# A change to a kernel

A Trainium2 kernel in raw Bass. Each change is traced through the code before it is run; then its result is given, and at the end why.

## The inputs

From the reference program:

~~~python
kernel_name = 'mk_adaln_d1_jaxref_r4_ee35c0'
~~~

The reference program's inputs, by name, type and shape:

~~~text
L0_attn_x: float32 [2, 2048, 256]
L0_attn_Wq: float32 [256, 1024]
L0_attn_Wk: float32 [256, 1024]
L0_attn_Wv: float32 [256, 1024]
L0_attn_Wo: float32 [1024, 256]
L0_ffn_g1: float32 [256]
L0_ffn_g2: float32 [256]
L0_ffn_Wq: float32 [256, 256]
L0_ffn_Wkc: float32 [64, 256]
L0_ffn_Wvc: float32 [64, 256]
L0_ffn_Wo: float32 [256, 256]
L0_ffn_Wr: float32 [8, 256]
L0_ffn_expert_bias: float32 [8]
L0_ffn_sW1: float32 [256, 256]
L0_ffn_sW2: float32 [256, 256]
L0_ffn_sW3: float32 [256, 256]
L0_ffn_eW1: float32 [8, 256, 256]
L0_ffn_eW2: float32 [8, 256, 256]
L0_ffn_eW3: float32 [8, 256, 256]
L0_c: float32 [2, 256]
L0_wmod: float32 [256, 1536]
~~~

## The kernel

This version passes the check below. Parts that the changes do not touch are left out, as marked.

~~~python
from contextlib import ExitStack
import concourse.bass as bass
from concourse import mybir
ALU = mybir.AluOpType
ACT = mybir.ActivationFunctionType
AX = mybir.AxisListType
F32 = mybir.dt.float32
F32R = mybir.dt.float32r
BF16 = mybir.dt.bfloat16
P = 128
D = 256
KD = D // P
NB = 2
SEQ = 2048
TOK = NB * SEQ
# ... lines 16 to 21 stand in the diff
H1 = 16
DH = 64
# ... lines 24 to 29 stand in the diff
NE = 8
FF = 256
KF = FF // P
START = 1
def begin_counts(nc, sems):
    for s in sems:
        nc.tensor.sem_inc(s, START)
# ... lines 37 to 50 left out
def modulation_rows(nc, sems, block_name, ctx, A, rows, bc, plus_one):
    sb = lambda n, s, d: ctx.enter_context(nc.sbuf_tensor(block_name + n, s, d))
# ... lines 53 to 59 left out
    def load(sp):
        sp.dma_start(c_raw[:], A["cT"]).then_inc(s_in, 16)
        for j, row in enumerate(rows):
            sp.dma_start(wmod[:, :, j, :], A["wmod"][:, :, row, :]).then_inc(s_in, 16)
# ... lines 64 to 78 left out
    def vector(dve):
# ... lines 80 to 84 left out
        for j in range(len(rows)):
            for b in range(NB):
                dve.wait_ge(s_mm, n + 1)
                add = 1.0 if plus_one[j] else 0.0
                nc.vector.tensor_scalar(bc[:, j, b, :], ps[n % 2][:, 0:D], add, None, ALU.add).then_inc(s_out, 1)
                n += 1
    return load, scalar, tensor, vector, (s_out, n_of(rows))
def floor_gate(nc, dve, gate, size, s_g):
    nc.vector.tensor_scalar(size, gate, -1.0, 0.25, ALU.mult, ALU.max).then_inc(s_g, 1)
# ... lines 94 to 96 left out
    nc.vector.tensor_scalar(gate, gate, 0.0, 2.0, ALU.is_ge, ALU.mult).then_inc(s_g, 1)
    dve.wait_ge(s_g, 3)
    nc.vector.tensor_scalar(gate, gate, -1.0, None, ALU.add).then_inc(s_g, 1)
    dve.wait_ge(s_g, 4)
    nc.vector.tensor_tensor(gate, gate, size, ALU.mult).then_inc(s_g, 1)
def n_of(rows):
    return NB * len(rows)
def newton_rsqrt(nc, dve, root, var, scratch, wait, done):
    nc.vector.tensor_tensor(scratch, root, root, ALU.mult).then_inc(done, 1)
    wait(1)
    nc.vector.scalar_tensor_tensor(out=scratch, in0=var, scalar=-0.5, in1=scratch, op0=ALU.mult, op1=ALU.mult).then_inc(done, 1)
    wait(2)
    nc.vector.scalar_tensor_tensor(out=root, in0=scratch, scalar=1.5, in1=root, op0=ALU.add, op1=ALU.mult).then_inc(done, 1)
    wait(3)
def windowed_attention(nc, sems, A, x1):
    with ExitStack() as ctx:
        sb = lambda n, s, d: ctx.enter_context(nc.sbuf_tensor("wa_" + n, s, d))
        bank = lambda n: ctx.enter_context(nc.psum_tensor("wa_" + n, [P, 512], F32))
        wqkv = [sb(f"wqkv{s}", [P, KD, 3 * H1 * DH], F32R) for s in ("hi", "lo")]
        wo = [sb(f"wo{s}", [P, H1, D], F32R) for s in ("hi", "lo")]
        ident = sb("ident", [P, P], F32)
# ... lines 118 to 127 stand in the diff
                nc, sems, "wa0_", c2, A, (0, 1, 2), bc, (False, True, False))
            block = c2.enter_context(nc.Block())
            parts = [(raw[:, i * 1536:(i + 1) * 1536],
                      [w[:].rearrange("p k n -> p (k n)")[:, i * 1536:(i + 1) * 1536] for w in wqkv]) for i in range(4)]
            parts += [(raw_o[:, i * 2048:(i + 1) * 2048],
                       [w[:].rearrange("p h n -> p (h n)")[:, i * 2048:(i + 1) * 2048] for w in wo]) for i in range(2)]
            @block.sync
            def _(sp):
                load(sp)
                for i in range(4):
                    sp.dma_start(raw[:, i * 1536:(i + 1) * 1536],
                                 A["wqkv"].rearrange("p k n -> p (k n)")[:, i * 1536:(i + 1) * 1536]).then_inc(s_w, 16)
# ... lines 140 to 147 left out
            def _(act):
                mscalar(act)
                for i, (src, (hi, lo)) in enumerate(parts):
                    act.wait_ge(s_w, 16 * (i + 1 if i < 4 else 6 + 2 * (i - 4)))
                    nc.scalar.copy(hi, src).then_inc(s_hi, 1)
            @block.vector
            def _(dve):
# ... lines 155 to 158 left out
                for i, (src, (hi, lo)) in enumerate(parts):
                    dve.wait_ge(s_hi, i + 1)
                    nc.vector.tensor_tensor(lo, src, hi.bitcast(F32), ALU.subtract).then_inc(s_lo, 1)
# ... lines 162 to 165 left out
            def _(pool):
                nc.gpsimd.memset(ident[:], 0.0).then_inc(s_id, 1)
                nc.gpsimd.memset(mask[:], 0.0).then_inc(s_m, 1)
# ... lines 169 to 172 left out
                nc.gpsimd.affine_select(out=mask[:], in_=mask[:], compare_op=ALU.is_ge, fill=NEG, base=0,
                                        pattern=[[0, NC], [1, KW]], channel_multiplier=-1).then_inc(s_m, 1)
                pool.wait_ge(s_m, 2)
                nc.gpsimd.affine_select(out=mask[:], in_=mask[:], compare_op=ALU.is_ge, fill=NEG, base=WIN,
                                        pattern=[[0, NC], [-1, KW]], channel_multiplier=1).then_inc(s_m, 1)
                pool.wait_ge(s_m, 3)
                nc.gpsimd.memset(mask[:, 0, 0:WIN], NEG).then_inc(s_m, 1)
                pool.wait_ge(s_m, 4)
        xa = sb("xa", [P, CT, D], F32)
        xr = sb("xr", [P, CT, D], F32)
        stats = sb("stats", [P, CT, 6], F32)
# ... lines 184 to 201 stand in the diff
        b_s = [bank("b_s0"), bank("b_s1")]
        b_t, b_o = bank("b_t"), bank("b_o")
        b_wo = [bank("b_wo0"), bank("b_wo1")]
        names = ("nwt x xr bn ag var sd rs xn hm h hT hhi hlo vp vhi vlo vhalo s ttr exp rc pn t thi tlo pv ohi olo wo "
# ... lines 206 to 284 stand in the diff
                        need("rc", CT * i + t + 1, apart=True)
                        for hd in range(2):
# ... lines 287 to 294 stand in the diff
                n = CT * i + t
                need("ttr", n + 1)
                for hd in range(2):
                    p = prob[:, n % RING, hd, WIN:]
                    x = nc.scalar.activation(p, p, ACT.Exp, bias=nmax[:, n % RING, hd:hd + 1], scale=-1.0,
                                             accum_out=rsum[:, n % RING, hd:hd + 1])
                x.then_inc(S["exp"], 1)
            def t_hi(need, i, t):
                need("t", CT * i + t + 1)
                need("pv", 2 * i)
                for a, e, at in pt_places(t):
                    x = nc.scalar.copy(pT[0][:, :, at:at + e - a],
                                       b_t[:, 0:2 * KW].rearrange("p (h n) -> p h n", h=2)[:, :, a:e])
                x.then_inc(S["thi"], 1)
            def q_hi(need, i):
                need("pq", i + 1)
                need("s", CT * i)
                nc.scalar.copy(q_st[0:64, 0, :], b_q[0:64, :])
                nc.scalar.copy(q_st[0:64, 1, :], b_q[64:P, :]).then_inc(S["qhi"], 1)
# ... lines 314 to 363 stand in the diff
                nc.vector.memset(pT[w][:].bitcast(F32), 0.0).then_inc(S["init"], 1)
            dve.wait_ge(S["init"], INIT)
            def lo(out, psum, hi, sem=None):
                x = nc.vector.tensor_tensor(out, psum, hi.bitcast(F32), ALU.subtract)
                if sem:
                    x.then_inc(S[sem], 1)
            def ttr(need, i, t):
                n = CT * i + t
                need("s", n + 1)
# ... lines 373 to 379 stand in the diff
            def recip(need, i, t):
                n = CT * i + t
                need("exp", n + 1)
                nc.vector.reciprocal(rinv[:, n % RING, :], rsum[:, n % RING, :]).then_inc(S["rc"], 1)
            def t_lo(need, i, t):
                need("thi", CT * i + t + 1)
                pl = pt_places(t)
                for a, e, at in pl:
                    lo(pT[1][:, :, at:at + e - a], b_t[:, 0:2 * KW].rearrange("p (h n) -> p h n", h=2)[:, :, a:e],
                       pT[0][:, :, at:at + e - a], "tlo" if (a, e, at) == pl[-1] else None)
            def q_lo(need, i):
                need("qhi", i + 1)
                lo(q_st[64:P, 0, :], b_q[0:64, :], q_st[0:64, 0, :])
# ... lines 393 to 467 stand in the diff
            def project(out, col0, need):
                for n, (a, e) in enumerate(SPLIT3):
                    for k in range(KD):
                        x = nc.tensor.matmul(out, wqkv[a][:, k, col0:col0 + P], hT[e][:, k, :],
                                             start=(n == 0 and k == 0), stop=(n == 2 and k == KD - 1))
                return x
            def pq(need, i):
                need("qlo", i)
                project(b_q[:], P * i, need).then_inc(S["pq"], 1)
            def pk(need, i):
                need("klo", i)
                project(b_k[:], H1 * DH + P * i, need).then_inc(S["pk"], 1)
            def scores(need, i, t):
# ... lines 481 to 494 stand in the diff
                need("pn", n + 1)
                need("tlo", n, apart=True)
                for hd in range(2):
                    p = prob[:, n % RING, hd, :]
                    nc.tensor.transpose(b_t[:, KW * hd:KW * hd + WIN], p[0:WIN, 0:P], ident[0:WIN, 0:WIN])
                    x = nc.tensor.transpose(b_t[:, KW * hd + WIN:KW * hd + KW], p[:, P:], ident[:])
                x.then_inc(S["t"], 1)
            def pv(need, i, hd):
                need("tlo", CT * (i + 1))
# ... lines 504 to 515 stand in the diff
                        x = nc.tensor.matmul(b_wo[t // 2][:, D * (t % 2):D * (t % 2) + D], oT[a][:, hd, P * t:P * t + P],
                                             wo[e][:, 2 * i + hd, :], start=(first and t % 2 == 0),
# ... lines 518 to 576 stand in the diff
    loads = sum(len(src[0]) for src in sources)
    def load(sp):
        for drams, raw, hi, lo in sources:
            for dram, at in drams:
                sp.dma_start(at, dram).then_inc(s_w, 16)
    def scalar(act):
        act.wait_ge(s_w, 16 * loads)
        for drams, raw, hi, lo in sources:
            nc.scalar.copy(hi, raw).then_inc(s_hi, 1)
    def vector(dve):
        for i, (drams, raw, hi, lo) in enumerate(sources):
            dve.wait_ge(s_hi, i + 1)
            nc.vector.tensor_tensor(lo, raw, hi.bitcast(F32), ALU.subtract).then_inc(s_lo, 1)
    return load, scalar, vector
def make_ident(nc, pool, ident, s_id):
    nc.gpsimd.memset(ident[:], 0.0).then_inc(s_id, 1)
# ... lines 593 to 595 left out
def latent_attention(nc, sems, A, x1, x2):
    with ExitStack() as ctx:
        sb = lambda n, s, d: ctx.enter_context(nc.sbuf_tensor("la_" + n, s, d))
        wq = [sb(f"wq{s}", [P, KD, H2, P], F32R) for s in ("hi", "lo")]
        wk = [sb(f"wk{s}", [P, KD, P], F32R) for s in ("hi", "lo")]
        wv = [sb(f"wv{s}", [P, KD, D], F32R) for s in ("hi", "lo")]
        wo = [sb(f"wo{s}", [P, H2, D], F32R) for s in ("hi", "lo")]
        ident = sb("ident", [P, P], F32)
        bc = sb("bc", [P, 2, NB, D], F32)
        g1 = sb("g1", [P, D], F32)
        with ExitStack() as c2:
# ... lines 607 to 612 left out
            load, mscalar, mtensor, mvector, (s_bc, n_bc) = modulation_rows(
                nc, sems, "la0_", c2, A, (3, 4), bc, (False, True))
# ... lines 615 to 641 left out
        xa = sb("xa", [P, CT, D], F32)
# ... lines 643 to 645 left out
        rstd = sb("rstd", [P, CT], F32)
        var = sb("var", [P, CT], F32)
        newton = sb("newton", [P, CT], F32)
        rrms = sb("rrms", [P, CT], F32)
        ms = sb("ms", [P, CT], F32)
        nxT = [sb(f"nxT{s}", [P, KD, CH], F32R) for s in ("hi", "lo")]
        q_st = sb("q_st", [P, H2, SEQ], F32R)
        kk = [sb(f"k{s}", [P, SEQ], F32R) for s in ("hi", "lo")]
        v_st = sb("v_st", [P, KT, P], F32R)
        q_now = sb("q_now", [P, H2, P], F32R)
        prob = sb("prob", [P, H2, SEQ], F32)
# ... lines 657 to 662 left out
        pT = [sb(f"pT{s}", [P, KT, 2, P], F32R) for s in ("hi", "lo")]
        oT = [sb(f"oT{s}", [P, H2, P], F32R) for s in ("hi", "lo")]
        b_s = ctx.enter_context(nc.psum_tensor("la_b_s", [P, 4, 512], F32))
        b_t = [ctx.enter_context(nc.psum_tensor(f"la_b_t{i}", [P, 512], F32)) for i in range(2)]
        b_o = ctx.enter_context(nc.psum_tensor("la_b_o", [P, 512], F32))
# ... lines 668 to 672 left out
        S = {n: sems.take("la_" + n) for n in [*PREP, *TILE, "carrier"]}
# ... lines 674 to 683 left out
                        eng.sem_inc(S["carrier"], 1)
                with eng.Fori(0, NC) as c:
                    def need(name, n, apart=False):
                        g = b * NC + c
                        if name in PREP:
                            eng.wait_ge(S[name], START + g * PREP[name] + max(n, 0))
                        else:
                            eng.wait_ge(S[name], START + b * (NT * TILE[name]))
                        if apart or eng is nc.sync:
                            eng.sem_inc(S["carrier"], 1)
# ... lines 694 to 702 left out
                            eng.sem_inc(S["carrier"], 1)
# ... lines 704 to 734 left out
        def _(act):
# ... lines 736 to 753 left out
            def t_hi(need, m, h):
                for j in range(4):
                    need("t", 4 * m + j + 1)
                    need("pv", m // 2)
                    nc.scalar.copy(pT[0][:, 4 * j:4 * j + 4, h % 2, :],
                                   b_t[j % 2][:].rearrange("p (k n) -> p k n", k=4)).then_inc(S["thi"], 1)
            def o_hi(need, pair, k):
                need("pv", pair + 1)
                need("y", pair // 2)
                nc.scalar.copy(oT[0][:, 2 * k:2 * k + 2, :],
                               b_o[:, 0:2 * P].rearrange("p (h n) -> p h n", h=2)).then_inc(S["ohi"], 1)
# ... lines 765 to 790 left out
        def _(dve):
            def lo(out, psum, hi):
                return nc.vector.tensor_tensor(out, psum, hi.bitcast(F32), ALU.subtract)
# ... lines 794 to 801 left out
                nc.vector.tensor_scalar(var[:], mv[:, :, 1], EPS_LN, None, ALU.add).then_inc(S["var"], 1)
# ... lines 803 to 853 left out
            def t_lo(need, m, h):
                for j in range(4):
                    need("thi", 4 * m + j + 1)
                    lo(pT[1][:, 4 * j:4 * j + 4, h % 2, :], b_t[j % 2][:].rearrange("p (k n) -> p k n", k=4),
                       pT[0][:, 4 * j:4 * j + 4, h % 2, :]).then_inc(S["tlo"], 1)
            def o_lo(need, pair, k):
                need("ohi", pair + 1)
                lo(oT[1][:, 2 * k:2 * k + 2, :], b_o[:, 0:2 * P].rearrange("p (h n) -> p h n", h=2),
                   oT[0][:, 2 * k:2 * k + 2, :]).then_inc(S["olo"], 1)
# ... lines 863 to 885 left out
        def _(pe):
# ... lines 887 to 939 left out
            def pv(need, pair):
                need("tlo", 8 * pair + 8)
                need("olo", pair)
                for k in range(KT):
                    for w in range(2):
                        x = nc.tensor.matmul(b_o[:, 0:2 * P], v_st[:, k, :], pT[w][:, k, :, :].rearrange("p h n -> p (h n)"),
                                             start=(k == 0 and w == 0), stop=(k == KT - 1 and w == 1))
                x.then_inc(S["pv"], 1)
            def out_proj(need):
                need("olo", 0)
                need("res", -1)
                for h in range(H2):
                    for n, (a, e) in enumerate(SPLIT3):
                        x = nc.tensor.matmul(b_y[:, 0:D], oT[a][:, h, :], wo[e][:, h, :], start=(h == 0 and n == 0),
                                             stop=(h == H2 - 1 and n == 2))
                x.then_inc(S["y"], 1)
# ... lines 956 to 964 left out
            def drain(need, b):
                for m in range(H2):
                    if m % 2 == 0:
                        pv(need, (m - 4) // 2)
                    if m < 2:
                        transposes(need, m - 2, (m - 2) % H2, False)
                out_proj(need)
# ... lines 972 to 978 stand in the diff
        bc = sb("bc", [P, 1, NB, D], F32)
        gate_size = sb("gate_size", [P, NB, D], F32)
        ident = sb("ident", [P, P], F32)
        g2 = sb("g2", [P, D], F32)
        bias = sb("bias", [P, NE], F32)
        rank = sb("rank", [P, NE], F32)
        wr = [sb(f"wr{s}", [P, KD, P], F32R) for s in ("hi", "lo")]
        with ExitStack() as c2:
            raw = c2.enter_context(nc.sbuf_tensor("ex_raw", [P, KD * P], F32))
            s_id, s_in, s_g, s_rank = (sems.take("ex0_" + n) for n in ("id", "in", "g", "rank"))
            load, mscalar, mtensor, mvector, (s_bc, n_bc) = modulation_rows(nc, sems, "ex0_", c2, A, (5,), bc, (False,))
# ... lines 990 to 993 left out
            def _(sp):
                load(sp)
                wload(sp)
                sp.dma_start(g2[:], A["g2"].to_broadcast([P, D])).then_inc(s_in, 16)
                sp.dma_start(bias[:], A["bias"].to_broadcast([P, NE])).then_inc(s_in, 16)
# ... lines 999 to 1019 left out
        xfT = [sb(f"xfT{s}", [P, KD, TOK], F32R) for s in ("hi", "lo")]
        comb = sb("comb", [P, TT, NX], F32)
        with ExitStack() as c2:
            sb2 = lambda n, s, d: c2.enter_context(nc.sbuf_tensor("ro_" + n, s, d))
            xa = sb2("xa", [P, CT, D], F32)
# ... lines 1025 to 1028 left out
            newton = sb2("newton", [P, CT], F32)
# ... lines 1030 to 1037 left out
            PER = dict(sq=CT, ms=1, sd=1, rs=1, nwt=3, nr=CT, nx=CT, xT=KD, xhi=KD, xlo=KD, lg=1, lgc=1, lt=1, lb=1)
# ... lines 1039 to 1043 left out
            def chunks(eng, body):
                with eng.Fori(0, NG) as g:
                    def need(name, n, apart=False):
                        eng.wait_ge(S[name], START + g * PER[name] + max(n, 0))
                        if apart:
                            eng.sem_inc(S["carrier"], 1)
                    body(need, g)
            wide = lambda a: a.rearrange("p (t o) -> p t o", o=1).to_broadcast([P, TT, NE])
            @block.scalar
            def _(act):
                def body(need, g):
# ... lines 1055 to 1074 left out
            def _(pool):
                nc.gpsimd.memset(comb[:, :, NE:NX], 1.0).then_inc(S["one"], 1)
                def body(need, g):
                    for t in range(CT):
                        need("nr", t + 1, apart=True)
                        nc.gpsimd.tensor_tensor(xa[:, t, :], xa[:, t, :], g2[:], ALU.mult).then_inc(S["nx"], 1)
# ... lines 1081 to 1083 left out
            def _(dve):
                def body(need, g):
# ... lines 1086 to 1136 left out
            def _(pe):
                def body(need, g):
# ... lines 1139 to 1158 left out
        w13 = [[sb(f"w13_{i}{s}", [P, 2 * KD, FF], F32R) for s in ("hi", "lo")] for i in range(2)]
        w2 = [[sb(f"w2_{i}{s}", [P, KF, D], F32R) for s in ("hi", "lo")] for i in range(2)]
        act_f = sb("act_f", [P, KF, CH], F32)
        hid = sb("hid", [P, KF, CH], F32)
        hT = [[sb(f"hT_{i}{s}", [P, KF, CH], F32R) for s in ("hi", "lo")] for i in range(2)]
# ... lines 1164 to 1170 left out
        S = {n: sems.take("ex_" + n) for n in [*STEP, *LOAD, *LAST, "carrier"]}
# ... lines 1172 to 1175 left out
                def need(name, n, apart=False):
                    value = s * STEP[name] + n if name in STEP else order * LOAD[name] + n
                    if isinstance(value, int) and value <= 0:
                        return
                    eng.wait_ge(S[name], START + value)
                    if apart or eng is nc.sync:
                        eng.sem_inc(S["carrier"], 1)
# ... lines 1183 to 1214 left out
                sp.sem_inc(S["carrier"], 1)
                sp.dma_start(x_res[:], x1[:, bass.ds(g * CT, CT), :]).then_inc(S["xr"], 16)
                sp.wait_ge(S["fa"], START + g + 1)
                sp.sem_inc(S["carrier"], 1)
# ... lines 1219 to 1247 left out
        def _(dve):
# ... lines 1249 to 1258 left out
                    nc.vector.tensor_tensor(hid[:, f, :], b_u[f][:], act_f[:, f, :], ALU.mult).then_inc(S["hm"], 1)
            def last(need, w, number, g, par):
# ... lines 1261 to 1279 left out
        def _(pe):
# ... lines 1281 to 1292 left out
            def last(need, w, number, g, par):
# ... lines 1294 to 1327 left out
def program(nc, x, arrays, out):
    A = arrays
# ... lines 1330 to 1334 left out
    with nc.sbuf_tensor("x2_resident", [P, TOK // P, D], F32) as x2:
# ... lines 1336 to 1351 left out
~~~

## The check

Each version is built for the chip and then run in the instruction-level simulator with its race detector on. The run must end, and the outputs must be finite and agree with the reference within bounds. A version can fail by a data race, a semaphore race, a deadlock, NaN or inf, wrong values, a read of memory that it has not written, or a refusal by the build. The simulator fills memory that was never written with NaN and refuses most reads of bytes that still belong to an earlier tile.

## Change 1, to the kernel above

~~~diff
--- before.py
+++ after.py
@@ -16,6 +16,7 @@
 CH = 512
 CT = CH // P
 NC = SEQ // CH
+NG = NB * NC
 NT = SEQ // P
 EPS_LN = 1e-5
 EPS_RMS = 1e-6
@@ -24,6 +25,7 @@
 WIN = 64
 HP = H1 // 2
 KW = WIN + P
+SW = 2 * P
 NEG = -3.0e38
 H2 = 4
 KT = SEQ // P
@@ -118,10 +120,10 @@
         mask = sb("mask", [P, NC, KW], BF16)
         mask0 = sb("mask0", [P, KW], BF16)
         bc = sb("bc", [P, 3, NB, D], F32)
-        gate_abs = sb("gate_abs", [P, NB, D], F32)
         with ExitStack() as c2:
             raw = c2.enter_context(nc.sbuf_tensor("wa_raw", [P, KD * 3 * H1 * DH], F32))
             raw_o = c2.enter_context(nc.sbuf_tensor("wa_raw_o", [P, H1 * D], F32))
+            gate_abs = c2.enter_context(nc.sbuf_tensor("wa_gate_abs", [P, NB, D], F32))
             sem = lambda n: sems.take("wa0_" + n)
             s_w, s_hi, s_lo, s_id, s_m, s_g = (sem(n) for n in ("w", "hi", "lo", "id", "m", "g"))
             load, mscalar, mtensor, mvector, (s_bc, n_bc) = modulation_rows(
@@ -184,18 +186,19 @@
         mv = sb("mv", [P, CT, 2], F32)
         rstd = sb("rstd", [P, CT], F32)
         var = sb("var", [P, CT], F32)
+        gated = sb("gated", [P, 2, D], F32)
         newton = sb("newton", [P, CT], F32)
         hT = [sb(f"hT{s}", [P, KD, CH], F32R) for s in ("hi", "lo")]
         v_st = sb("v_st", [P, CT + 1, H1, P], F32R)
-        kk = [sb(f"k{s}", [P, 2, WIN + CH], F32R) for s in ("hi", "lo")]
-        k_halo = [sb(f"k_halo{s}", [P, HP, 2, WIN], F32R) for s in ("hi", "lo")]
+        kk = sb("kk", [P, 2, 2, CH - P + SW], F32R)
+        k_halo = sb("k_halo", [P, HP, 2, 2, WIN], F32R)
         q_st = sb("q_st", [P, 2, CH], F32R)
-        RING = 6
+        RING = CT
         prob = sb("prob", [P, RING, 2, 2 * P], F32)
         nmax = sb("nmax", [P, RING, 2], F32)
         rsum = sb("rsum", [P, RING, 2], F32)
         rinv = sb("rinv", [P, RING, 2], F32)
-        PTW = (CT + 1) * KW
+        PTW = (CT + 1) * SW
         pT = [sb(f"pT{s}", [P, 2, PTW], F32R) for s in ("hi", "lo")]
         oT = [sb(f"oT{s}", [P, 2, CH], F32R) for s in ("hi", "lo")]
         b_q, b_k = bank("b_q"), bank("b_k")
@@ -206,79 +209,91 @@
                  "pq pk qhi qlo khi klo kdup krest ksave mask res1 res2 out init carrier").split()
         S = {n: sems.take("wa_" + n) for n in names}
         PER = dict(x=16, xr=16, bn=CT, ag=CT, nwt=3, var=1, sd=1, rs=1, xn=CT, hm=CT, h=CT, hT=KD, hhi=KD, hlo=KD,
-                   vp=2 * CT, vhi=2 * CT, vlo=2 * CT, vhalo=16, s=HP * CT, ttr=HP * CT, exp=HP * CT, rc=HP * CT,
+                   vp=2 * CT, vhi=2 * CT, vlo=2 * CT, vhalo=32, s=HP * CT, ttr=HP * CT, exp=HP * CT, rc=HP * CT,
                    pn=HP * CT, t=HP * CT, thi=HP * CT, tlo=HP * CT, pv=2 * HP, ohi=2 * HP, olo=2 * HP, wo=2 * HP,
-                   pq=HP, pk=HP, qhi=HP, qlo=HP, khi=HP, klo=HP, kdup=64 * HP, krest=32 * HP, ksave=32 * HP,
-                   mask=1, res1=CT, res2=1, out=16)
+                   pq=HP, pk=HP, qhi=HP, qlo=HP, khi=HP, klo=HP, kdup=32 * HP, krest=16 * HP, ksave=16 * HP,
+                   mask=1, res1=CT, res2=CT, out=16)
         begin_counts(nc, [S[n] for n in PER])
         INIT = 8
         block = ctx.enter_context(nc.Block())
-        def chunks(eng, body):
-            with eng.Fori(0, NB) as b:
-                with eng.Fori(0, NC) as c:
-                    g = b * NC + c
-                    def need(name, n, apart=False):
-                        eng.wait_ge(S[name], START + g * PER[name] + max(n, 0))
-                        if apart or eng is nc.sync:
-                            eng.sem_inc(S["carrier"], 1)
-                    body(need, b, c, g)
+        def counts(eng, m, following):
+            def need(name, n, apart=False):
+                eng.wait_ge(S[name], START + m * PER[name] + (n if following else max(n, 0)))
+                if apart or eng is nc.sync:
+                    eng.sem_inc(S["carrier"], 1)
+            return need
+        def chunks(eng, first, body):
+            first(counts(eng, 0, False), 0)
+            with eng.Fori(0, NG) as g:
+                body(counts(eng, g, False), counts(eng, g + 1, True), g, (g + 1) & (NG - 1))
+        def of_batch(g, row):
+            b = (g >> (NC.bit_length() - 1)) & (NB - 1)
+            return bc[:, row, bass.ds(b, 1), :].rearrange("p o d -> p (o d)")
         def pt_places(t):
-            halo = 0 if t == 0 else KW * t + P
-            own = KW * CT + WIN if t == CT - 1 else KW * (t + 1)
+            halo = 0 if t == 0 else SW * t + P
+            own = SW * CT + P if t == CT - 1 else SW * (t + 1)
             if own == halo + WIN:
                 return [(0, KW, halo)]
             return [(0, WIN, halo), (WIN, KW, own)]
-        BLOCK_AT = [0] + [P * j for j in range(CT - 1)] + [CH - KW]
+        BLOCK_AT = [0] + [P * j for j in range(CT - 1)] + [CH - SW]
         @block.sync
         def _(sp):
-            def body(need, b, c, g):
-                def restore(i):
-                    for w in range(2):
-                        sp.dma_start(kk[w][:, :, 0:WIN].bitcast(F32), k_halo[w][:, i, :, :].bitcast(F32)).then_inc(S["krest"], 16)
-                need("hlo", 0)
-                need("h", 0)
-                need("hT", 0, apart=True)
-                sp.dma_start(xa[:], A["x"][:, bass.ds(g * CT, CT), :]).then_inc(S["x"], 16)
-                need("out", 0, apart=True)
+            def load_x(nxt, m):
+                nxt("hT", 0)
+                sp.dma_start(xa[:], A["x"][:, bass.ds(m * CT, CT), :]).then_inc(S["x"], 16)
+            def value_halo(nxt, half):
+                nxt("pv", 8 * half - 8)
+                nxt("vhalo", 16 * half)
+                sp.dma_start(v_st[WIN:P, 0, 8 * half:8 * half + 8, :].bitcast(F32),
+                             v_st[WIN:P, CT, 8 * half:8 * half + 8, :].bitcast(F32)).then_inc(S["vhalo"], 16)
+            def keys(need, i):
+                need("s", CT * i)
+                need("ksave", 16 * i)
+                sp.dma_start(kk[:, :, :, 0:WIN].bitcast(F32), k_halo[:, i, :, :, :].bitcast(F32)).then_inc(S["krest"], 16)
+                need("klo", i + 1)
+                sp.dma_start(kk[64:P, :, 0, WIN:WIN + CH].bitcast(F32), kk[0:64, :, 0, WIN:WIN + CH].bitcast(F32)).then_inc(S["kdup"], 16)
+                sp.dma_start(kk[0:64, :, 1, WIN:WIN + CH].bitcast(F32), kk[64:P, :, 1, WIN:WIN + CH].bitcast(F32)).then_inc(S["kdup"], 16)
+                need("kdup", 32 * (i + 1))
+                need("krest", 16 * (i + 1))
+                sp.dma_start(k_halo[:, i, :, :, :].bitcast(F32), kk[:, :, :, CH:CH + WIN].bitcast(F32)).then_inc(S["ksave"], 16)
+            def first(nxt, m):
+                load_x(nxt, m)
+                value_halo(nxt, 0)
+                value_halo(nxt, 1)
+                keys(nxt, 0)
+            def body(need, nxt, g, m):
+                load_x(nxt, m)
+                need("out", 0)
                 sp.dma_start(xr[:], A["x"][:, bass.ds(g * CT, CT), :]).then_inc(S["xr"], 16)
-                need("pv", 0)
-                sp.dma_start(v_st[WIN:P, 0, :, :].bitcast(F32), v_st[WIN:P, CT, :, :].bitcast(F32)).then_inc(S["vhalo"], 16)
-                for i in range(HP):
-                    need("s", CT * i)
-                    need("ksave", 32 * i)
-                    restore(i)
-                    need("khi", i + 1)
-                    sp.dma_start(kk[0][64:P, 0, WIN:].bitcast(F32), kk[0][0:64, 0, WIN:].bitcast(F32)).then_inc(S["kdup"], 16)
-                    sp.dma_start(kk[0][0:64, 1, WIN:].bitcast(F32), kk[0][64:P, 1, WIN:].bitcast(F32)).then_inc(S["kdup"], 16)
-                    need("klo", i + 1)
-                    sp.dma_start(kk[1][64:P, 0, WIN:].bitcast(F32), kk[1][0:64, 0, WIN:].bitcast(F32)).then_inc(S["kdup"], 16)
-                    sp.dma_start(kk[1][0:64, 1, WIN:].bitcast(F32), kk[1][64:P, 1, WIN:].bitcast(F32)).then_inc(S["kdup"], 16)
-                    need("kdup", 64 * (i + 1))
-                    need("krest", 32 * (i + 1))
-                    for w in range(2):
-                        sp.dma_start(k_halo[w][:, i, :, :].bitcast(F32), kk[w][:, :, CH:].bitcast(F32)).then_inc(S["ksave"], 16)
-                need("res2", 1, apart=True)
+                for i in range(1, HP):
+                    keys(need, i)
+                    if i == 6:
+                        value_halo(nxt, 0)
+                value_halo(nxt, 1)
+                keys(nxt, 0)
+                need("res2", CT)
                 sp.dma_start(x1[:, bass.ds(g * CT, CT), :], xr[:]).then_inc(S["out"], 16)
             sp.wait_ge(S["init"], INIT)
-            chunks(sp, body)
+            chunks(sp, first, body)
             sp.wait_ge(S["out"], START + 16 * NB * NC)
-            sp.wait_ge(S["ksave"], START + 32 * HP * NB * NC)
+            sp.wait_ge(S["ksave"], START + 16 * (HP * NB * NC + 1))
         @block.gpsimd
         def _(pool):
             nc.gpsimd.memset(v_st[:, CT, :, :].bitcast(F32), 0.0).then_inc(S["init"], 1)
             nc.gpsimd.memset(v_st[0:WIN, 0, :, :].bitcast(F32), 0.0).then_inc(S["init"], 1)
-            for w in range(2):
-                nc.gpsimd.memset(k_halo[w][:].bitcast(F32), 0.0).then_inc(S["init"], 1)
+            nc.gpsimd.memset(k_halo[:].bitcast(F32), 0.0).then_inc(S["init"], 1)
+            nc.gpsimd.memset(kk[:, :, :, WIN + CH:].bitcast(F32), 0.0).then_inc(S["init"], 1)
             nc.gpsimd.memset(prob[:, :, :, 0:WIN], 0.0).then_inc(S["init"], 1)
             nc.gpsimd.memset(mask0[:], 0.0).then_inc(S["init"], 1)
-            def body(need, b, c, g):
+            def modulate(nxt, m, t):
+                nxt("xn", t + 1, apart=True)
+                nc.gpsimd.tensor_tensor(xa[:, t, :], xa[:, t, :], of_batch(m, 1), ALU.mult).then_inc(S["hm"], 1)
+                nxt("hm", t + 1, apart=True)
+                nc.gpsimd.tensor_tensor(xa[:, t, :], xa[:, t, :], of_batch(m, 0), ALU.add).then_inc(S["h"], 1)
+            def first(nxt, m):
                 for t in range(CT):
-                    need("xn", t + 1, apart=True)
-                    nc.gpsimd.tensor_tensor(xa[:, t, :], xa[:, t, :], bc[:, 1, bass.ds(b, 1), :].rearrange("p o d -> p (o d)"),
-                                            ALU.mult).then_inc(S["hm"], 1)
-                    need("hm", t + 1, apart=True)
-                    nc.gpsimd.tensor_tensor(xa[:, t, :], xa[:, t, :], bc[:, 0, bass.ds(b, 1), :].rearrange("p o d -> p (o d)"),
-                                            ALU.add).then_inc(S["h"], 1)
+                    modulate(nxt, m, t)
+            def body(need, nxt, g, m):
                 for i in range(HP):
                     for t in range(CT):
                         r = (CT * i + t) % RING
@@ -287,8 +302,11 @@
                             p = prob[:, r, hd, WIN:]
                             x = nc.gpsimd.tensor_scalar(p, p, rinv[:, r, hd:hd + 1], 1.0, ALU.mult, ALU.mult)
                         x.then_inc(S["pn"], 1)
+                    if i in (4, 5):
+                        modulate(nxt, m, 2 * (i - 4))
+                        modulate(nxt, m, 2 * (i - 4) + 1)
             pool.wait_ge(S["init"], INIT)
-            chunks(pool, body)
+            chunks(pool, first, body)
         @block.scalar
         def _(act):
             def exp(need, i, t):
@@ -314,50 +332,77 @@
             def k_hi(need, i):
                 need("pk", i + 1)
                 need("s", CT * i)
-                need("ksave", 32 * i)
-                nc.scalar.copy(kk[0][0:64, 0, WIN:], b_k[0:64, :])
-                nc.scalar.copy(kk[0][64:P, 1, WIN:], b_k[64:P, :]).then_inc(S["khi"], 1)
+                need("ksave", 16 * i)
+                nc.scalar.copy(kk[0:64, 0, 0, WIN:WIN + CH], b_k[0:64, :])
+                nc.scalar.copy(kk[64:P, 0, 1, WIN:WIN + CH], b_k[64:P, :]).then_inc(S["khi"], 1)
             def o_hi(need, i, hd):
                 need("pv", 2 * i + hd + 1)
                 need("wo", 2 * (i - 1) + hd + 1)
                 nc.scalar.copy(oT[0][:, hd, :], b_o[:]).then_inc(S["ohi"], 1)
-            def body(need, b, c, g):
-                need("var", 1)
+            def root(nxt):
+                nxt("var", 1)
                 nc.scalar.activation(rstd[:], var[:], ACT.Sqrt).then_inc(S["sd"], 1)
+            def h_hi(nxt, k):
+                nxt("hT", k + 1)
+                nc.scalar.copy(hT[0][:, k, :], (b_k, b_q)[k][:]).then_inc(S["hhi"], 1)
+            def v_hi(nxt, n):
+                half, t = n // CT, n % CT
+                nxt("vp", n + 1)
+                nxt("vhalo", 16 * (half + 1))
+                nc.scalar.copy(v_st[:, t + 1, 8 * half:8 * half + 8, 0:DH],
+                               (b_q, b_k)[n % 2][:].rearrange("p (h n) -> p h n", h=8)).then_inc(S["vhi"], 1)
+            def first(nxt, m):
+                root(nxt)
                 for k in range(KD):
-                    need("hT", k + 1)
-                    nc.scalar.copy(hT[0][:, k, :], (b_q, b_k)[k][:]).then_inc(S["hhi"], 1)
+                    h_hi(nxt, k)
                 for n in range(2 * CT):
-                    t, half = n // 2, n % 2
-                    need("vp", n + 1)
-                    need("vhalo", 16)
-                    nc.scalar.copy(v_st[:, t + 1, 8 * half:8 * half + 8, 0:DH],
-                                   (b_q, b_k)[half][:].rearrange("p (h n) -> p h n", h=8)).then_inc(S["vhi"], 1)
-                q_hi(need, 0)
-                k_hi(need, 0)
+                    v_hi(nxt, n)
+                k_hi(nxt, 0)
+                q_hi(nxt, 0)
+            def body(need, nxt, g, m):
                 for i in range(HP + 1):
                     now, last = i < HP, i > 0
+                    if last:
+                        t_hi(need, i - 1, 0)
+                        t_hi(need, i - 1, 1)
+                    if i == HP:
+                        v_hi(nxt, 0)
+                        v_hi(nxt, 1)
+                    if last:
+                        t_hi(need, i - 1, 2)
                     if now:
                         exp(need, i, 0)
                         exp(need, i, 1)
-                    if last:
-                        t_hi(need, i - 1, 0)
+                    if i == HP:
+                        v_hi(nxt, 2)
+                    if last:
+                        t_hi(need, i - 1, 3)
                     if now:
                         exp(need, i, 2)
-                    if last:
-                        t_hi(need, i - 1, 1)
+                    if i + 1 < HP:
+                        k_hi(need, i + 1)
+                    if i + 1 == HP:
+                        h_hi(nxt, 0)
                     if now:
                         exp(need, i, 3)
+                    if last:
+                        o_hi(need, i - 1, 0)
                     if i + 1 < HP:
                         q_hi(need, i + 1)
-                        k_hi(need, i + 1)
-                    if last:
-                        t_hi(need, i - 1, 2)
-                        t_hi(need, i - 1, 3)
-                        o_hi(need, i - 1, 0)
+                    if i + 1 == HP:
+                        h_hi(nxt, 1)
+                    if i == 2:
+                        root(nxt)
+                    if i == HP:
+                        v_hi(nxt, 3)
+                    if last:
                         o_hi(need, i - 1, 1)
+                for n in range(CT, 2 * CT):
+                    v_hi(nxt, n)
+                k_hi(nxt, 0)
+                q_hi(nxt, 0)
             act.wait_ge(S["init"], INIT)
-            chunks(act, body)
+            chunks(act, first, body)
         @block.vector
         def _(dve):
             for w in range(2):
@@ -373,7 +418,7 @@
                 need("t", n - RING + 1, apart=True)
                 m = mask0[:] if t == 0 else mask[:, 1, :]
                 for hd in range(2):
-                    x = nc.vector.tensor_tensor_reduce(prob[:, n % RING, hd, WIN:], b_s[t % 2][:, KW * hd:KW * hd + KW], m,
+                    x = nc.vector.tensor_tensor_reduce(prob[:, n % RING, hd, WIN:], b_s[t % 2][:, SW * hd:SW * hd + KW], m,
                                                        -float(DH) ** -0.5, 3.4e38, ALU.add, ALU.min,
                                                        nmax[:, n % RING, hd:hd + 1])
                 x.then_inc(S["ttr"], 1)
@@ -393,75 +438,114 @@
                 lo(q_st[64:P, 1, :], b_q[64:P, :], q_st[0:64, 1, :], "qlo")
             def k_lo(need, i):
                 need("khi", i + 1)
-                lo(kk[1][0:64, 0, WIN:], b_k[0:64, :], kk[0][0:64, 0, WIN:])
-                lo(kk[1][64:P, 1, WIN:], b_k[64:P, :], kk[0][64:P, 1, WIN:], "klo")
+                lo(kk[0:64, 1, 0, WIN:WIN + CH], b_k[0:64, :], kk[0:64, 0, 0, WIN:WIN + CH])
+                lo(kk[64:P, 1, 1, WIN:WIN + CH], b_k[64:P, :], kk[64:P, 0, 1, WIN:WIN + CH], "klo")
             def o_lo(need, i, hd):
                 need("ohi", 2 * i + hd + 1)
                 lo(oT[1][:, hd, :], b_o[:], oT[0][:, hd, :], "olo")
-            def body(need, b, c, g):
-                need("x", 16)
-                need("ttr", 0)
-                nc.vector.tensor_copy(mask0[:], mask[:, bass.ds(c, 1), :].rearrange("p o d -> p (o d)")).then_inc(S["mask"], 1)
+            def moments(nxt):
+                nxt("x", 16)
                 for t in range(CT):
                     nc.vector.bn_stats(stats[:, t, :], xa[:, t, :]).then_inc(S["bn"], 1)
+            def variances(nxt):
                 for t in range(CT):
-                    need("bn", t + 1, apart=True)
+                    nxt("bn", t + 1, apart=True)
                     nc.vector.bn_aggr(mv[:, t, :], stats[:, t, :]).then_inc(S["ag"], 1)
-                need("ag", CT)
+                nxt("ag", CT)
                 nc.vector.tensor_scalar(var[:], mv[:, :, 1], EPS_LN, None, ALU.add).then_inc(S["var"], 1)
-                need("sd", 1)
+            def inverse_roots(nxt):
+                nxt("sd", 1)
                 nc.vector.reciprocal(rstd[:], rstd[:]).then_inc(S["rs"], 1)
-                need("rs", 1)
-                newton_rsqrt(nc, dve, rstd[:], var[:], newton[:], lambda k: need("nwt", k), S["nwt"])
+                nxt("rs", 1)
+                newton_rsqrt(nc, dve, rstd[:], var[:], newton[:], lambda k: nxt("nwt", k), S["nwt"])
+            def normalise(nxt):
                 for t in range(CT):
                     nc.vector.tensor_scalar(xa[:, t, :], xa[:, t, :], mv[:, t, 0:1], rstd[:, t:t + 1],
                                             ALU.subtract, ALU.mult).then_inc(S["xn"], 1)
+            def h_lo(nxt, k):
+                nxt("hhi", k + 1)
+                lo(hT[1][:, k, :], (b_k, b_q)[k][:], hT[0][:, k, :], "hlo")
+            def v_lo(nxt, n):
+                half, t = n // CT, n % CT
+                nxt("vhi", n + 1)
+                lo(v_st[:, t + 1, 8 * half:8 * half + 8, DH:P], (b_q, b_k)[n % 2][:].rearrange("p (h n) -> p h n", h=8),
+                   v_st[:, t + 1, 8 * half:8 * half + 8, 0:DH], "vlo")
+            def first(nxt, m):
+                moments(nxt)
+                variances(nxt)
+                inverse_roots(nxt)
+                normalise(nxt)
                 for k in range(KD):
-                    need("hhi", k + 1)
-                    lo(hT[1][:, k, :], (b_q, b_k)[k][:], hT[0][:, k, :], "hlo")
+                    h_lo(nxt, k)
                 for n in range(2 * CT):
-                    t, half = n // 2, n % 2
-                    need("vhi", n + 1)
-                    lo(v_st[:, t + 1, 8 * half:8 * half + 8, DH:P], (b_q, b_k)[half][:].rearrange("p (h n) -> p h n", h=8),
-                       v_st[:, t + 1, 8 * half:8 * half + 8, 0:DH], "vlo")
+                    v_lo(nxt, n)
+                k_lo(nxt, 0)
+                q_lo(nxt, 0)
+            def body(need, nxt, g, m):
+                need("ttr", 0)
+                nc.vector.tensor_copy(mask0[:], mask[:, bass.ds(g & (NC - 1), 1), :].rearrange("p o d -> p (o d)")).then_inc(S["mask"], 1)
                 need("mask", 1)
-                q_lo(need, 0)
-                k_lo(need, 0)
                 for i in range(HP + 1):
                     now, last = i < HP, i > 0
+                    if last:
+                        t_lo(need, i - 1, 0)
+                        t_lo(need, i - 1, 1)
+                    if i == HP:
+                        v_lo(nxt, 0)
+                        v_lo(nxt, 1)
                     if now:
                         ttr(need, i, 0)
                         ttr(need, i, 1)
+                    if last:
+                        t_lo(need, i - 1, 2)
+                    if i == HP:
+                        v_lo(nxt, 2)
+                    if now:
                         recip(need, i, 0)
                         ttr(need, i, 2)
-                    if last:
-                        t_lo(need, i - 1, 0)
+                        recip(need, i, 1)
+                    if last:
+                        t_lo(need, i - 1, 3)
                     if now:
-                        recip(need, i, 1)
                         ttr(need, i, 3)
-                    if last:
-                        t_lo(need, i - 1, 1)
+                    if i + 1 < HP:
+                        k_lo(need, i + 1)
+                    if i + 1 == HP:
+                        h_lo(nxt, 0)
                     if now:
                         recip(need, i, 2)
-                    if i + 1 < HP:
-                        q_lo(need, i + 1)
+                    if last:
+                        o_lo(need, i - 1, 0)
                     if now:
                         recip(need, i, 3)
                     if i + 1 < HP:
-                        k_lo(need, i + 1)
-                    if last:
-                        t_lo(need, i - 1, 2)
-                        t_lo(need, i - 1, 3)
-                        o_lo(need, i - 1, 0)
+                        q_lo(need, i + 1)
+                    if i + 1 == HP:
+                        h_lo(nxt, 1)
+                    if i == HP:
+                        v_lo(nxt, 3)
+                    if i == 1:
+                        moments(nxt)
+                    if i == 2:
+                        variances(nxt)
+                    if i == 3:
+                        inverse_roots(nxt)
+                        normalise(nxt)
+                    if last:
                         o_lo(need, i - 1, 1)
+                for n in range(CT, 2 * CT):
+                    v_lo(nxt, n)
+                k_lo(nxt, 0)
+                q_lo(nxt, 0)
                 need("wo", 2 * HP)
                 need("xr", 16)
                 for t in range(CT):
-                    nc.vector.tensor_tensor(xa[:, t, :], b_wo[t // 2][:, D * (t % 2):D * (t % 2) + D],
-                                            bc[:, 2, bass.ds(b, 1), :].rearrange("p o d -> p (o d)"), ALU.mult).then_inc(S["res1"], 1)
-                need("res1", CT)
-                nc.vector.tensor_tensor(xr[:], xr[:], xa[:], ALU.add).then_inc(S["res2"], 1)
-            chunks(dve, body)
+                    need("res2", t - 1)
+                    nc.vector.tensor_tensor(gated[:, t % 2, :], b_wo[t // 2][:, D * (t % 2):D * (t % 2) + D],
+                                            of_batch(g, 2), ALU.mult).then_inc(S["res1"], 1)
+                    need("res1", t + 1)
+                    nc.vector.tensor_tensor(xr[:, t, :], xr[:, t, :], gated[:, t % 2, :], ALU.add).then_inc(S["res2"], 1)
+            chunks(dve, first, body)
         @block.tensor
         def _(pe):
             SPLIT3 = ((0, 0), (0, 1), (1, 0))
@@ -481,14 +565,14 @@
                 n = CT * i + t
                 if t == 0:
                     need("qlo", i + 1)
-                    need("kdup", 64 * (i + 1))
-                    need("krest", 32 * (i + 1))
+                    need("kdup", 32 * (i + 1))
+                    need("krest", 16 * (i + 1))
                     need("klo", i + 1)
                 need("ttr", n - 1)
                 for hd in range(2):
                     for w in range(2):
-                        x = nc.tensor.matmul(b_s[t % 2][:, KW * hd:KW * hd + KW], q_st[:, hd, P * t:P * t + P],
-                                             kk[w][:, hd, P * t:P * t + KW], start=(w == 0), stop=(w == 1))
+                        x = nc.tensor.matmul(b_s[t % 2][:, SW * hd:SW * hd + SW], q_st[:, hd, P * t:P * t + P],
+                                             kk[:, w, hd, P * t:P * t + SW], start=(w == 0), stop=(w == 1))
                 x.then_inc(S["s"], 1)
             def transposes(need, i, t):
                 n = CT * i + t
@@ -504,12 +588,14 @@
                 need("olo", 2 * i + hd)
                 for j in range(CT + 1):
                     for w in range(2):
-                        x = nc.tensor.matmul(b_o[:, BLOCK_AT[j]:BLOCK_AT[j] + KW], v_st[:, j, 2 * i + hd, :],
-                                             pT[w][:, hd, KW * j:KW * j + KW], start=(j == 0 and w == 0),
+                        x = nc.tensor.matmul(b_o[:, BLOCK_AT[j]:BLOCK_AT[j] + SW], v_st[:, j, 2 * i + hd, :],
+                                             pT[w][:, hd, SW * j:SW * j + SW], start=(j == 0 and w == 0),
                                              stop=(j == CT and w == 1), skip_group_check=True)
                 x.then_inc(S["pv"], 1)
             def out_proj(need, i, hd, ts):
                 need("olo", 2 * i + hd + 1)
+                if i == 0 and hd == 0:
+                    need("res2", 0)
                 for t in ts:
                     for n, (a, e) in enumerate(SPLIT3):
                         first = i == 0 and hd == 0 and n == 0
@@ -518,59 +604,85 @@
                                              stop=(i == HP - 1 and hd == 1 and n == 2), skip_group_check=True)
                 if ts[-1] == CT - 1:
                     x.then_inc(S["wo"], 1)
-            def body(need, b, c, g):
+            def h_transposes(nxt, k):
+                nxt("h", CT)
+                nxt("klo", 0)
+                nxt("qlo", 0)
+                for t in range(CT):
+                    x = nc.tensor.transpose((b_k, b_q)[k][:, P * t:P * t + P], xa[:, t, P * k:P * k + P], ident[:])
+                x.then_inc(S["hT"], 1)
+            def values(nxt, n):
+                half, t = n // CT, n % CT
+                nxt("hlo", KD)
+                nxt("vlo", n - 1)
+                for x_part, (a, e) in enumerate(SPLIT3):
+                    for k in range(KD):
+                        x = nc.tensor.matmul((b_q, b_k)[n % 2][:], hT[a][:, k, P * t:P * t + P],
+                                             wqkv[e][:, k, 2 * H1 * DH + 512 * half:2 * H1 * DH + 512 * half + 512],
+                                             start=(x_part == 0 and k == 0), stop=(x_part == 2 and k == KD - 1))
+                x.then_inc(S["vp"], 1)
+            def first(nxt, m):
                 for k in range(KD):
-                    need("h", CT)
-                    need("klo", 0)
-                    need("qlo", 0)
-                    for t in range(CT):
-                        x = nc.tensor.transpose((b_q, b_k)[k][:, P * t:P * t + P], xa[:, t, P * k:P * k + P], ident[:])
-                    x.then_inc(S["hT"], 1)
-                need("hlo", KD)
+                    h_transposes(nxt, k)
                 for n in range(2 * CT):
-                    t, half = n // 2, n % 2
-                    need("vlo", n - 1)
-                    for m, (a, e) in enumerate(SPLIT3):
-                        for k in range(KD):
-                            x = nc.tensor.matmul((b_q, b_k)[half][:], hT[a][:, k, P * t:P * t + P],
-                                                 wqkv[e][:, k, 2 * H1 * DH + 512 * half:2 * H1 * DH + 512 * half + 512],
-                                                 start=(m == 0 and k == 0), stop=(m == 2 and k == KD - 1))
-                    x.then_inc(S["vp"], 1)
-                need("vlo", 2 * CT)
-                need("res2", 0)
-                pq(need, 0)
-                pk(need, 0)
-                for i in range(HP + 2):
-                    now, last, before = i < HP, 0 < i <= HP, i > 1
+                    values(nxt, n)
+                nxt("vlo", 2 * CT)
+                pk(nxt, 0)
+                pq(nxt, 0)
+            def body(need, nxt, g, m):
+                for i in range(HP + 1):
+                    now, last, before = i < HP, i > 0, i > 1
+                    if last:
+                        transposes(need, i - 1, 0)
+                    if before:
+                        out_proj(need, i - 2, 0, [0, 1, 2, 3])
+                    if last:
+                        transposes(need, i - 1, 1)
                     if now:
                         scores(need, i, 0)
                         scores(need, i, 1)
+                    if i == HP:
+                        values(nxt, 0)
+                        values(nxt, 1)
                     if before:
-                        out_proj(need, i - 2, 0, [0, 1, 2, 3])
+                        out_proj(need, i - 2, 1, [0, 1])
+                    if last:
+                        transposes(need, i - 1, 2)
                     if now:
                         scores(need, i, 2)
-                    if last:
-                        transposes(need, i - 1, 0)
+                    if before:
+                        out_proj(need, i - 2, 1, [2, 3])
+                    if i == HP:
+                        values(nxt, 2)
+                    if last:
+                        transposes(need, i - 1, 3)
                     if now:
                         scores(need, i, 3)
-                    if last:
-                        transposes(need, i - 1, 1)
+                    if i + 1 < HP:
+                        pk(need, i + 1)
+                    if i + 1 == HP:
+                        h_transposes(nxt, 0)
+                    if last:
+                        pv(need, i - 1, 0)
                     if i + 1 < HP:
                         pq(need, i + 1)
-                        pk(need, i + 1)
-                    if last:
-                        transposes(need, i - 1, 2)
-                        transposes(need, i - 1, 3)
-                    if before:
-                        out_proj(need, i - 2, 1, [0, 1])
-                    if last:
-                        pv(need, i - 1, 0)
-                    if before:
-                        out_proj(need, i - 2, 1, [2, 3])
+                    if i + 1 == HP:
+                        h_transposes(nxt, 1)
+                    if i == HP:
+                        values(nxt, 3)
                     if last:
                         pv(need, i - 1, 1)
+                values(nxt, CT)
+                values(nxt, CT + 1)
+                out_proj(need, HP - 1, 0, [0, 1, 2, 3])
+                values(nxt, CT + 2)
+                out_proj(need, HP - 1, 1, [0, 1, 2, 3])
+                values(nxt, CT + 3)
+                nxt("vlo", 2 * CT)
+                pk(nxt, 0)
+                pq(nxt, 0)
             pe.wait_ge(S["init"], INIT)
-            chunks(pe, body)
+            chunks(pe, first, body)
 SPLIT3 = ((0, 0), (0, 1), (1, 0))
 def split_weights(nc, sems, name, sources):
     s_w, s_hi, s_lo = (sems.take(f"{name}_{n}") for n in ("raw", "hi", "lo"))
@@ -972,7 +1084,6 @@
             phases(pe, prep, tile, drain)
 def experts(nc, sems, A, x1, x2, out):
     NX = NE + 1
-    NG = TOK // CH
     TT = TOK // P
     with ExitStack() as ctx:
         sb = lambda n, s, d: ctx.enter_context(nc.sbuf_tensor("ex_" + n, s, d))
~~~

### Trace

1. Hunks in order.
   - Constants: module-level `NG` = 8, `SW` = 256.
   - `gate_abs` moves into `c2`.
   - New `gated`. `kk` becomes [P,2,2,640], `k_halo` [P,8,2,2,64], `RING` 6 to 4, `PTW` 5*256.
   - `PER`: vhalo 32, kdup/krest/ksave halved, res2 = CT.
   - `counts`/`chunks` become one loop over g plus a `first` prologue. `pt_places` and `BLOCK_AT` use `SW`.
   - SP, Pool, ACT, DVE and PE bodies are pipelined: chunk g+1's norm, hT, V, K0 and Q0 run inside body g.
   - Scores and pv are 256 wide. The residual goes through `gated`. `experts` loses its local `NG` (4096/512 = 8, same value).

2. Space, in bytes per partition. wqkv 49152, wo 32768, ident 512, masks 1536+384, bc 6144, xa and xr 8192, stats/mv/rstd/var/newton 176, gated 2048, hT 8192, v_st 40960, kk 10240, k_halo 8192, q_st 4096, prob 8192, nmax/rsum/rinv 96, pT 20480, oT 8192. The sum is 209552 against about 208 KiB, the usable size the Trainium skill gives on its SBUF page. It fits by about 3,200. `x2_resident` (32768) could not have coexisted with the old version's about 207500 either, so it is not live here.

3. Are all bytes read by the wider scores written? `kk[:, w, hd, P*t:P*t+SW]` at t=3 reads 384..639. Columns 0..63 come from krest, 64..575 from k_hi/k_lo/kdup, and 576..639 from the new Pool memset. Init count: Pool has v_st twice, k_halo, kk, prob, mask0 = 6, and DVE two pT memsets, giving `INIT` = 8. `b_s` holds 2*256 = 512 fp32, one bank; ttr reads `SW*hd` to `+KW`, so the extra 64 columns are ignored.

4. pT placement. t=0: halo 0, own 256 (block 1, output at 0). t=2: halo 640 = block 2 + 128, output 128+128 = 256, correct. t=3: halo 896 = block 3 + 128, output 256+128 = 384; own 1152 = block 4 + 128, output 256+128 = 384, correct. Unused columns stay zero from the full memset. The first pv matmul clears the bank's bits, and later columns overwrite first, as the skill's PSUM page states.

5. Ring of 4. ttr(n) waits `t` ≥ n-3, so transpose n-4 is done, which implies pn, rc and exp of n-4. Could that wait deadlock? ttr(i,0) needs T(i-1,0), which PE issues first in iteration i. ttr(i,1) needs S(i,1) and T(i-1,1), both before T(i-1,2). ttr(i,3) needs T(i-1,3) and S(i,3); T3 needs tlo(i-1,2), which DVE does before recip(i,0). thi(i-1,3) comes after exp(i,1) on ACT, whose ttr is earlier. No cycle.

6. Key path counts. `first` issues keys 0; body g issues 1..7, then the next 0. ksave before keys(i) is 128g+16i, matching `need("ksave", 16*i)`. k_hi(i+1) waits for ksave 16(i+1) and s 4(i+1), so scores i and the save of i are done before kk is overwritten. scores(i,0) waits for kdup 32(i+1), krest, klo and qlo. The final wait 16*(64+1) matches 65 saves. Both kdup DMAs share a semaphore but only the full 32 is awaited.

7. Value halo. With `following`, half 0 waits pv ≥ 16(g+1)-8, that is pairs 0..3 = heads 0..7; half 1 waits 16(g+1). v_hi(nxt,0..3) waits vhalo 32(g+1)+16, so heads 0..7 are already read and their halo is copied. v_hi(4..7) waits 32 more, after pv(7,1). Does PE reach pv(7,1)? Before it come values(3) (vlo 2, available) and pv(7,0); olo 15 follows from ACT o_hi(7,0), which precedes v_hi(3). values(6) needs v_lo(4), issued after pv(7,1). No cycle.

8. Banks b_q/b_k. h_transposes(nxt,·) wait klo and qlo at 8(g+1): K and Q of pair 7 were read out in iteration 6. values(0) and (1) wait hlo KD, so both banks are drained; values(n) waits vlo n-1, meaning v_lo(n-2) released the same parity. pk/pq(nxt,0) wait vlo 8. Bank orders agree: hT uses (b_k,b_q)[k], V uses (b_q,b_k)[n%2] on all three engines.

9. Does the early norm disturb live data? load_x waits hT 2(g+1), the transposes of the chunk already in use. The residual no longer writes xa. moments runs at i=1, variances and root at i=2, inverse_roots and normalise at i=3, modulate on Pool at i=4,5 (t = 0..3), transposes at i=7. ACT's `root` stands after q_hi(3), DVE's variances after q_lo(3), so they meet. hT is overwritten by h_hi only after PE's h_transposes, behind pk/pq(7); the skill states that matmuls complete in program order.

10. Residual. gated slot t%2: t=2 waits res2 ≥ 4g+1, t=3 waits 4g+2, t=0 waits 4g. Each add waits res1 t+1. SP's store waits res2 4g+4. PE's first `b_wo` write of a chunk is out_proj(0,0) at i=2, carrying `need("res2", 0)`, so the removed early wait has a replacement. oT slots: o_hi(0,·) waits wo 16g, clamped at zero.

11. Indices. `m` = (g+1)&7 keeps the x load in range: the last trip reloads chunk 0 harmlessly. Batch = (g>>2)&1, mask row g&3, both right. Whether shifts and masks on the loop value are accepted is not shown; nothing printed speaks against them. mask0 is rewritten after ttr 32g and the mask wait precedes its use. `gate_abs` serves only the setup block in `c2`.

12. Forecast: no fault was met on any traced schedule. The riskiest new access is the next chunk's V written over v_st while pv for heads 8..15 still runs; `nxt("vhalo", 16 * (half + 1))` behind `nxt("pv", 8 * half - 8)` closes it. Remaining doubt is the tight space and the index expressions.

Verdict before the run: it passes the check (chance of passing: 83 in 100).

### Result

The version passed the check.

## Why change 1 passed

A near version failed with a semaphore race:

~~~text
SemaphoreRace: Activation (I-814) waits for semaphore $128 wa_vhalo >= 17, which can be met by SP (I-241) (incremented it to 17) and also by SP (I-244) (incremented it to 33): on hardware the wait may pass after either.
~~~

From that version to this one:

~~~diff
--- before.py
+++ after.py
@@ -244,4 +244,5 @@
             def value_halo(nxt, half):
                 nxt("pv", 8 * half - 8)
+                nxt("vhalo", 16 * half)
                 sp.dma_start(v_st[WIN:P, 0, 8 * half:8 * half + 8, :].bitcast(F32),
                              v_st[WIN:P, CT, 8 * half:8 * half + 8, :].bitcast(F32)).then_inc(S["vhalo"], 16)
~~~

The weak spot is the `vhalo` semaphore, which two DMAs per chunk raise by 16 each. ACT's `nxt("vhalo", 16 * (half + 1))` must mean that the copy of half 0 has landed before `v_hi` overwrites `v_st[:, CT]` for heads 0 to 7.

In the prologue m = 0 and `following` is False, so `max(n, 0)` clamps and both `pv` waits ask for 1. Both are met at once, and they leave `value_halo(nxt, 0)` and `value_halo(nxt, 1)` unordered. The line that holds is `nxt("vhalo", 16 * half)`: half 1 is issued only once the count is 1 + 16 = 17, so only half 0 can bring it to 17. Half 0 of chunk m waits for 1 + 32m, which keeps it behind the previous chunk's copies.

The near version lacks exactly that line. Its message says that ACT's wait for `wa_vhalo >= 17` can be met by SP I-241 (to 17) and by I-244 (to 33). These are likely the two prologue copies.

The message points to the rule for two DMAs in flight on one semaphore, as here: an increment that the wait does not count must be ordered after that wait or after the increments that the wait counts. The DMA page agrees. Each of these DMAs posts its 16 as separate engine completions, so two in flight on one semaphore can fill a count before the first has landed. The same line stands in the loop's calls. No run shows the loop without it failing.

On a chip. No chip run of this version is shown, and a pass in the simulator leaves that open.

The trace in hindsight. The forecast was right, but no step named the line that decides it. Step 7 recounted the `vhalo` thresholds correctly for half 0 and took "their halo is copied" from the count without asking which DMA could supply it. Step 6 asked about a shared semaphore for `kdup` only.

Step 12 does not cover the prologue: there ACT's `vhalo` wait behind `nxt("pv", 8 * half - 8)` leaves the two copies unordered. The near version has both lines and fails at the prologue's count of 17; `nxt("vhalo", 16 * half)` orders the two copies.

Step 7 is false in "waits 32 more": after 32(g+1)+16 the next threshold is 32(g+1)+32, which is 16 more.

The pass settles the doubts on space and on the shift and mask indices. Step 2's claim that `x2_resident` is not live was inferred from the space of the old version, which passes the check; the calls around the line that allocates it are left out.

To carry over. When one DMA per chunk is split into two on the same semaphore and a consumer waits for the first one's count, check that the second is issued only after the first has completed or after the consumer's wait has passed, above all in a prologue where the other waits are already met.
